# A change to a kernel

A Trainium2 kernel in Tile. Each change is traced through the code before it is run; then its result is given, and at the end why.

## The inputs

From the reference program:

~~~python
kernel_name = 'mk_flamingo_gated_d1_seqx_r4_b3d528'
~~~

The reference program's inputs, by name, type and shape:

~~~text
x: float32 [4, 512, 256]
ctx_1024: float32 [4, 512, 256]
g_xattn: float32 [1]
g_ffn: float32 [1]
L0_xattn_W_kv: float32 [256, 512]
L0_xattn_W_q: float32 [256, 256]
L0_xattn_W_proj: float32 [256, 256]
L0_xattn_b_proj: float32 [256]
L0_ffn_gate_w: float32 [8, 256]
L0_ffn_w_up: float32 [8, 768, 256]
L0_ffn_w_down: float32 [8, 256, 384]
L0_ffn_sg_gate: float32 [384, 256]
L0_ffn_sg_up: float32 [384, 256]
L0_ffn_sg_down: float32 [256, 384]
~~~

## The kernel

This version passes the check below. Parts that the changes do not touch are left out, as marked.

~~~python
from contextlib import ExitStack
from itertools import islice
import concourse.bass as bass
import concourse.tile as tile
from concourse import mybir
from concourse.masks import make_identity
from concourse._compat import with_exitstack
F32 = mybir.dt.float32
FR = mybir.dt.float32r
BF = mybir.dt.bfloat16
I32 = mybir.dt.int32
U32 = mybir.dt.uint32
AF = mybir.ActivationFunctionType
ALU = mybir.AluOpType
AX = mybir.AxisListType
ENG = mybir.EngineType
PSUM = bass.MemoryType.PSUM
DRAM = bass.MemoryType.DRAM
P = 128
B, S, D = 4, 512, 256
H, HD = 16, 16
NT = S // P
GH = 4
NG = H // GH
E, F = 8, 384
N = B * S
RG = N + P
ROWS = E * RG + P
NSLOT = (2 * N) // P + E - 1
# ... lines 30 to 45 stand in the diff
    ctx: ExitStack,
    tc: tile.TileContext,
    x: bass.AP,
    memT: bass.AP,
    g_x: bass.AP,
    g_f: bass.AP,
    wkv: bass.AP,
    wq: bass.AP,
    wp: bass.AP,
    bp: bass.AP,
    gateT: bass.AP,
    upT: bass.AP,
    dnT: bass.AP,
    sguT: bass.AP,
    sdT: bass.AP,
    out: bass.AP,
):
    nc = tc.nc
    class Light:
        def __init__(self, n=0):
            self.n = n
    class InOrder:
        def __init__(self, eng):
            self.eng = eng
        def __getattr__(self, name):
            f = getattr(self.eng, name)
# ... lines 72 to 77 left out
    acts, vecs, gps = InOrder(nc.scalar), InOrder(nc.vector), InOrder(nc.gpsimd)
    const = ctx.enter_context(tc.tile_pool(name="const", bufs=1))
    dram = ctx.enter_context(tc.tile_pool(name="dram", bufs=1, space=DRAM))
    psum = ctx.enter_context(tc.tile_pool(name="psum", bufs=2, space=PSUM))
    def bank(tag, name):
        return psum.tile([P, 512], F32, tag=tag, name=name, bufs=NB[tag])
    def split(hi, lo, src, spare=None):
        if spare is not None:
            scalar.copy(spare, src)
        scalar.copy(hi, src)
        if spare is not None:
            nc.gpsimd.tensor_tensor(lo, spare, hi.bitcast(F32), ALU.subtract)
        else:
            vector.tensor_tensor(lo, src, hi.bitcast(F32), ALU.subtract)
    def part(hi, lo, src, eng, act=None):
        (act or scalar).copy(hi, src)
        eng.tensor_tensor(lo, src, hi.bitcast(F32), ALU.subtract)
    def mm3(ps, lh, ll, rh, rl, n, pause=0):
# ... lines 96 to 102 left out
    def run(*gens):
        for g in gens:
            for _ in g:
                pass
    def chain(*gens):
        for g in gens:
            yield from g
    def idle(n):
        for _ in range(n):
            yield
    shx = ctx.enter_context(ExitStack())
    shp = shx.enter_context(tc.tile_pool(name="shp", bufs=1, side="right"))
    late = ExitStack()
    lp1 = late.enter_context(tc.tile_pool(name="lp1", bufs=1, side="right"))
    att = ExitStack()
    aw = att.enter_context(tc.tile_pool(name="aw", bufs=1))
    ap2 = att.enter_context(tc.tile_pool(name="ap2", bufs=2))
# ... lines 120 to 123 left out
    WU = 2 * 2 * F
    WD = 3 * D
    sh = shp.tile([P, WU + WD], FR, name="sh")
    sl = shp.tile([P, WU + WD], FR, name="sl")
    wh = aw.tile([P, 2, 3 * D], FR, name="wh")
    wl = aw.tile([P, 2, 3 * D], FR, name="wl")
    ph = lp1.tile([P, 2, D], FR, name="ph")
    pl = lp1.tile([P, 2, D], FR, name="pl")
    gh = lp1.tile([P, 2, E], FR, name="gh")
    gl = lp1.tile([P, 2, E], FR, name="gl")
    tg = const.tile([P, 2], F32, name="tg")
    tgx = tg[:, 0:1]
    tgf = tg[:, 1:2]
    tgb = lp1.tile([P, D], F32, name="tgb")
# ... lines 138 to 145 stand in the diff
    wait = mybir.DependencyInfo(mybir.DependencyClass.Sync, mybir.DependencyReason.DATA)
    def load_x(b):
        xt = lp1.tile([P, NT, D], F32, tag="xt", name=f"xt_{b}", bufs=3)
        for i in range(2):
            InOrder(nc.sync).dma_start(
                out=xt[:, 2 * i : 2 * i + 2, :], in_=x[b, i * HT : (i + 1) * HT].rearrange("(t p) d -> p t d", p=P)
            )
        xin[b] = xt
    def load_c(b):
        ch = aw.tile([P, 2, S], FR, tag="ch", name=f"ch_{b}")
        cl = aw.tile([P, 2, S], FR, tag="cl", name=f"cl_{b}")
        ct = aw.tile([P, 2, S], F32, tag="ct", name=f"ct_{b}")
        InOrder(nc.sync).dma_start(out=ct, in_=memT[b].rearrange("(c p) n -> p c n", p=P))
        cin[b] = ch, cl, ct
    def load_w(src, nm, eng=None):
        w = src.shape[1]
# ... lines 162 to 168 stand in the diff
            vecs.bn_stats(st[:, t, :], xs(t))
            if t:
                vecs.bn_aggr(mv[:, t - 1, :], st[:, t - 1, :])
            yield Light()
        vecs.bn_aggr(mv[:, NT - 1, :], st[:, NT - 1, :])
# ... lines 174 to 179 stand in the diff
        early[nm] = h, y
    def layernorm(xs, outs, nm, vec, pool):
        st = lp1.tile([P, NT, 6], F32, tag="ln_st", name=f"lnst_{nm}", bufs=2)
        mv = lp1.tile([P, NT, 2], F32, tag="ln_mv", name=f"lnmv_{nm}", bufs=LNB)
        for t in range(NT):
            vec.bn_stats(st[:, t, :], xs(t))
            vec.bn_aggr(mv[:, t, :], st[:, t, :])
        y = lp1.tile([P, NT], F32, tag="ln_y", name=f"lny_{nm}", bufs=LNB)
        pool.tensor_scalar(y, mv[:, :, 1], 1e-5, None, ALU.add)
        pool.tensor_tensor(y, y, mhalf.to_broadcast([P, NT]), ALU.pow)
        yield
        for t in range(NT):
            vec.tensor_scalar(outs(t), xs(t), mv[:, t, 0:1], y[:, t : t + 1], ALU.subtract, ALU.mult)
    def spare(nm, on):
        return ap2.tile([P, S], F32, tag="spare", name=f"spare_{nm}", bufs=3) if on else None
    def halves_of(hi, lo, src, nm, relief):
        if relief == 2:
            sp = spare(nm, True)
            acts.copy(sp, src)
            nc.gpsimd.tensor_copy(hi, sp)
            nc.gpsimd.tensor_tensor(lo, sp, hi.bitcast(F32), ALU.subtract)
            yield
        elif relief:
            sp = spare(nm, True)
            acts.copy(sp, src)
            acts.copy(hi, src)
            nc.gpsimd.tensor_tensor(lo, sp, hi.bitcast(F32), ALU.subtract)
            yield
        else:
# ... lines 209 to 224 stand in the diff
    for i in range(3):
        qst.append(aw.tile([P, 2, 2, S], FR, name=f"qst{i}"))
        kst.append(aw.tile([P, 2, S], FR, name=f"kst{i}"))
    def fill_stacks(i, eng):
        eng.memset(qst[i].bitcast(F32), 0.0)
        eng.memset(kst[i].bitcast(F32), 1.0)
    def fill_vext(i):
        gps.memset(vext[i][:, :, :, HD:32], 0.0)
        gps.memset(vext[i][:, :, :, HD : HD + 1], 1.0)
    def prep_c(b):
        ch, cl, ct = cin[b]
        for c in range(2):
            part(ch[:, c], cl[:, c], ct[:, c], nc.gpsimd, acts)
            yield Light()
# ... lines 239 to 247 stand in the diff
            yield Light(D_XN if t == NT - 1 else 0)
# ... lines 249 to 254 stand in the diff
        tl = aw.tile([P, 2, S], FR, tag="tl", name=f"tl_{b}")
        xtt[b] = th, tl
        yield from transposed(lambda t, c: xn[:, t, c * P : (c + 1) * P], th, tl, f"x{b}")
        yield D_LO
    def values(b):
        ch, cl, _ = cin[b]
        for t in range(NT):
            ps = bank("ms", f"v_{b}_{t}")
            yield from mm3(
# ... lines 264 to 271 left out
            acts.copy(vext[b % 2][:, t, :, 0:HD], ps[:, 0:D].rearrange("p (h d) -> p h d", d=HD))
            yield
    def heads(n, sides=(1, 0), pinned=None, queue=None):
        b, j = n // 2, n % 2
        for side in sides:
            hi, lo = cin[b][:2] if side else xtt[b]
            ps = bank("ms" if n else "st", f"p_{n}_{side}")
            c0 = side * D + j * P
            yield from mm3(
# ... lines 281 to 283 left out
                lambda c: hi[:, c, :],
                lambda c: lo[:, c, :],
# ... lines 286 to 288 left out
            hl = ap2.tile([P, 2, S], FR, tag="hl", name=f"hl_{n}_{side}")
            if pinned:
                part(hl[:, 0, :], hl[:, 1, :], ps, *pinned)
            else:
                yield from halves_of(hl[:, 0, :], hl[:, 1, :], ps, f"h{n}_{side}", RH[side] if n > 1 else 0)
            dd = dram.tile([8, 48, S], F32, name=f"dd_{n}_{side}")
# ... lines 295 to 297 left out
            written.add((n, side))
            yield
    def stack(gg, sides=(1, 0), queue=None):
# ... lines 301 to 303 left out
        for side in sides:
            src = dds[n, side][o : o + GH].rearrange("(i t) r n -> t r i n", t=2)
            for t in range(2):
                r = slice(64 * t, 64 * t + 48)
                (queue or nc.sync).dma_start(out=k[r] if side else q[r, :, t, :], in_=src[t])
    def maxima(groups):
        def finish(gg, mx):
            mps = bank("ms", f"mt_{gg}")
            tensor.transpose(mps[0 : GH * NT, 0:P], mx.rearrange("p h t -> p (h t)"), ident)
            mt = ap2.tile([GH * NT, P], FR, tag="mt", name=f"mtn_{gg}")
            acts.activation(mt, mps[0 : GH * NT, 0:P], AF.Copy, scale=-1.0)
            nc.sync.dma_start(out=qst[gg % 3].bitcast(F32)[P - 1 : P], in_=mt.bitcast(F32))
# ... lines 316 to 335 left out
        for _ in range(D_MT):
            yield
        finish(*prev)
    def exact(gg):
# ... lines 340 to 342 left out
            attns[b] = (lp1 if b % 2 else aw).tile([P, NT, D], F32, tag="attn", name=f"attn_{b}")
# ... lines 344 to 354 left out
        for kt in range(NT):
            et = ap2.tile([P, GH, S], F32, tag="et", name=f"et_{gg}_{kt}")
            for i in range(GH):
                u = NT * kt + i
                if gg > 0 and u == D_AVS:
                    state["avs"]()
                if gg > 0 and u == D_FIN:
                    state["fin"]()
                more = gg == B * NG - 1 or (gg == B * NG - 2 and kt >= 2)
                ps = bank("mx" if more and i % 2 else "st", f"st_{gg}_{kt}_{i}")
# ... lines 365 to 367 left out
                acts.activation(et[:, i, :], ps, AF.Exp, scale=0.25)
                if i == 1:
# ... lines 370 to 373 left out
                    elif gg > 0:
                        state["av"]()
# ... lines 376 to 379 left out
        def copy_av():
            av_s = ap2.tile([P, S], F32, tag="avs", name=f"avs_{gg}", bufs=1)
            acts.copy(av_s, av)
            state["av_s"] = av_s
        def fin():
            attn = attns[b]
            av_s = state["av_s"]
# ... lines 387 to 391 left out
            vecs.reciprocal(rc, pv[:, :, HD])
            vecs.tensor_tensor(
                attn[:, :, g * 64 : (g + 1) * 64].rearrange("p t (h d) -> p t h d", d=HD),
                pv[:, :, 0:HD].rearrange("p (t h) d -> p t h d", t=NT),
                rc.rearrange("p (t h) -> p t h", t=NT).unsqueeze(3).to_broadcast([P, NT, GH, HD]),
                ALU.mult,
            )
        state["av"] = last_av
# ... lines 400 to 413 stand in the diff
                ps[:, 0:D],
                lambda c: ah[:, c, t * P : (t + 1) * P],
                lambda c: al[:, c, t * P : (t + 1) * P],
# ... lines 417 to 441 stand in the diff
            lambda c: gh[:, c, :],
            lambda c: gl[:, c, :],
# ... lines 444 to 477 stand in the diff
                ALU.is_equal,
            )
        mb = lp1.tile([P, NT, E], BF, tag="mb", name=f"mb_{b}")
        small.tensor_tensor(mb, oh[:, :, 0, :], oh[:, :, 1, :], ALU.add)
        for t in range(NT):
            i = b * NT + t
            small.tensor_tensor(macc[:, i + 1, :], macc[:, i, :], mb[:, t, :], ALU.add)
        small.tensor_scalar(sm[:, 2, :], sm[:, 1, :], 1.0, None, ALU.add)
        yield Light(D_RK)
        rp = bank("ms", f"rk_{b}")
        tensor.matmul(rp[:, 0 : NT * E], tri, mb.rearrange("p t e -> p (t e)"), start=True, stop=False)
        tensor.matmul(
            rp[:, 0 : NT * E],
            ones_bf,
            macc[:, b * NT : (b + 1) * NT, :].rearrange("p t e -> p (t e)"),
            start=False,
# ... lines 494 to 516 stand in the diff
                    out=rows_d,
                    out_offset=bass.IndirectOffsetOnAxis(ap=di[:, t, c : c + 1].bitcast(U32), axis=0),
                    in_=ent[:, t, c, :],
                    in_offset=None,
                    bounds_check=ROWS - 1,
                    oob_is_err=True,
                )
                tc.add_manual_dep(i.ins, state["pad"].ins.name, wait, reason="rows are filled once the pads lie there")
                tc.declare_no_dep(i.ins, group="rows", reason="no two scatters write the same row")
                tc.add_to_no_dep_group("rows", i.ins)
                scatters.append(i)
    def slot_table():
# ... lines 529 to 556 stand in the diff
    vecs.memset(ones_bf, 1.0)
    ones_w = lp1.tile([P, S], BF, tag="ls", name="ones_w")
    vecs.memset(ones_w, 1.0)
    ps = bank("ms", "warm")
    for _ in range(WARM):
        tensor.matmul(ps[:, 0:P], ones_bf, ones_bf, start=True, stop=True)
    load_x(0)
# ... lines 564 to 570 left out
    sync.dma_start(out=tg[:, 0:1], in_=g_x.rearrange("(o c) -> o c", o=1).to_broadcast([P, 1]))
    sync.dma_start(out=tg[:, 1:2], in_=g_f.rearrange("(o c) -> o c", o=1).to_broadcast([P, 1]))
    sync.dma_start(out=tgb, in_=bp.rearrange("(o c) -> o c", o=1).to_broadcast([P, D]))
    fill_stacks(0, gps)
    xt = xin[0]
    xn = aw.tile([P, NT, D], F32, tag="xn", name="xn_0")
    ln = layernorm(lambda t: xt[:, t, :], lambda t: xn[:, t, :], "a0", vecs, gps)
    next(ln)
    part(wh[:, :, wk], wl[:, :, wk], stk, vecs, acts)
    run(ln)
    ch, cl, ct = cin[0]
    for c in range(2):
        part(ch[:, c], cl[:, c], ct[:, c], gps, acts)
    part(wh[:, :, wq_], wl[:, :, wq_], stq, vecs, acts)
    th = aw.tile([P, 2, S], FR, tag="th", name="th_0")
    tl = aw.tile([P, 2, S], FR, tag="tl", name="tl_0")
    xtt[0] = th, tl
    for c in range(2):
        ps = bank("ms", f"tp_x0_{c}")
        for t in range(NT):
            tensor.transpose(ps[:, t * P : (t + 1) * P], xn[:, t, c * P : (c + 1) * P], ident)
        part(th[:, c], tl[:, c], ps, vecs, acts)
    run(heads(0, (1,), (vecs, acts), sync), heads(0, (0,), (vecs, acts), sync))
    stack(0, (1, 0), sync)
    ps = bank("ms", "warm")
    for _ in range(WARM2):
        tensor.matmul(ps, ones_bf, ones_w, start=True, stop=True)
    fill_stacks(1, gps)
    acts.activation(tg, tg, AF.Tanh)
    part(wh[:, :, wv], wl[:, :, wv], stv, vecs, acts)
    vecs.tensor_scalar(tgb, tgb, tgx, None, ALU.mult)
    run(moments(lambda t: xin[1][:, t, :], "a1"))
# ... lines 603 to 607 left out
    run(moments(lambda t: xin[2][:, t, :], "a2"))
# ... lines 609 to 616 left out
    slots = lp1.tile([1, NSLOT, E], F32, name="slots")
    gps.iota(
        slots, pattern=[[1, NSLOT], [0, E]], base=0, channel_multiplier=0, allow_small_or_imprecise_dtypes=True
# ... lines 620 to 622 left out
    def rest_of_start():
        stp, stg = load_w(wp, "p"), load_w(gateT, "g")
# ... lines 625 to 642 left out
    def shared_weights():
        pieces = [(sguT, c * P, k * F, F) for c in range(2) for k in range(2)]
# ... lines 645 to 647 left out
        for src, r, c, w in pieces + [(None, 0, 0, 0)]:
            if src is not None:
                st = ap2.tile([P, F], F32, tag="sst", name=f"sst_{o}")
# ... lines 651 to 658 left out
    class Turns:
        def __init__(self):
            self.now, self.open, self.chains, self.credit = 0, None, [], 0
        def add(self, *gens, first=False):
            c = [chain(*gens), self.now, first]
            self.chains.insert(0 if first else len(self.chains), c)
            return c
        def turn(self, rest=False):
            self.now += 1
            self.credit = min(self.credit + RATE, CAP)
            due = [c for c in self.chains if c[1] <= self.now and (c[2] or not rest)]
            if self.open:
                due = [self.open]
            while due and self.credit > 0:
                self.credit -= self.take(due.pop(0))
                if self.open:
                    break
        def take(self, c):
            r = next(c[0], "end")
            light = isinstance(r, Light)
            if light:
                r = r.n
            self.open = c if r is True else None
            if isinstance(r, str):
                self.chains.remove(c)
            else:
                c[1] = self.now + 1 + (0 if r is True else r or 0)
            return COST if light else 1
        def finish(self, c):
            while c in self.chains:
                self.take(self.open or c)
    turns = Turns()
    first = turns.add(values(0), heads(1))
    m = maxima(range(B * NG))
    for k in range(LEAD):
        next(m)
        turns.turn()
    turns.finish(first)
    load_c(1)
    stack(2)
    posts = [post(b) for b in range(B)]
    pending = []
    def until(u):
        while turns.now < u:
            yield Light(u - turns.now - 1)
    later = [g for b in range(B - 1) for g in (until(LEAD + NG * NT * NT * (b + 1) + D_SIDE), posts[b])]
    side = turns.add(rest_of_start(), shared_weights(), *later)
    for gg in range(B * NG):
        b, g = gg // NG, gg % NG
        if g == 0:
            if b + 1 < B:
                pc = turns.add(prep_c(b + 1), first=True)
                u = LEAD + NT * NT * gg
                px = turns.add(prep_x(b + 1), heads(2 * b + 2), first=True)
                pv = turns.add(until(u + U_V), values(b + 1), until(u + U_H), heads(2 * b + 3))
        for k, _ in enumerate(exact(gg)):
            next(m, None)
            turns.turn(REST[k % NT])
            if pending and (pending[0] // 2, 0) in written:
                stack(pending.pop(0))
        if g == 3:
            if b + 1 < B:
                turns.finish(pc)
                turns.finish(px)
                turns.finish(pv)
            if b + 1 == B:
                turns.finish(side)
            if b + 2 < B:
                load_c(b + 2)
                if b:
                    load_x(b + 2)
        if gg + 3 < B * NG:
            pending.append(gg + 3)
    class Item:
        pass
# ... lines 734 to 746 stand in the diff
                def w(t, c):
                    o = (2 * c + k) * F + f * P
                    return t[:, o : o + P]
                run(mm3(
                    ps[:, k * HT : (k + 1) * HT],
                    lambda c: w(sh, c),
                    lambda c: w(sl, c),
                    lambda c: it.xs[:, 0, c, :],
# ... lines 755 to 772 stand in the diff
                yp[:, 0:D],
                lambda f: it.fh[:, f, t * P : (t + 1) * P],
                lambda f: it.fl[:, f, t * P : (t + 1) * P],
                lambda f: sh[:, WU + f * D : WU + (f + 1) * D],
# ... lines 777 to 787 stand in the diff
        it.nm = f"r{s}"
        def load_():
            r0 = nc.values_load(meta[0:1, s : s + 1], engines=[ENG.SP], min_val=0, max_val=ROWS - P, skip_runtime_bounds_check_because="slot_table() keeps it in range")
            it.ent = fp.tile([P, 2], F32, tag="ent", name=f"ent_{it.nm}", bufs=6)
            i = nc.sync.dma_start(out=it.ent, in_=rows_d[bass.ds(r0, P), :])
            for j in scatters:
                tc.add_manual_dep(i.ins, j.ins.name, wait, reason="the list is complete")
            it.xg = fp.tile([P, D], F32, tag="xg", name=f"xg_{it.nm}", bufs=3)
            nc.gpsimd.indirect_dma_start(
# ... lines 797 to 799 left out
                in_offset=bass.IndirectOffsetOnAxis(ap=it.ent[:, 0:1].bitcast(U32), axis=0),
                bounds_check=RG - 1,
                oob_is_err=True,
            )
        def expert():
            it.e = nc.values_load(
                meta[0:1, NSLOT + s : NSLOT + s + 1],
# ... lines 807 to 809 left out
                skip_runtime_bounds_check_because="slot_table() keeps it in range",
            )
        def turn():
            tp = bank("ms", f"xt_{it.nm}")
            for c in range(2):
                tensor.transpose(tp[:, c * P : (c + 1) * P], it.xg[:, c * P : (c + 1) * P], ident)
            it.gx = shp.tile([P, 2, D], FR, tag="xs", name=f"gx_{it.nm}", bufs=2)
            split(it.gx[:, 0, :], it.gx[:, 1, :], tp[:, 0:D])
        def dyn(w, o, n):
            return w[:, bass.ds(it.e, 1), o : o + n].rearrange("p a f -> p (a f)")
        it.load = load_
        it.expert = expert
        it.turn = turn
        it.xh = lambda c: it.gx[:, 0, c * P : (c + 1) * P]
# ... lines 824 to 830 stand in the diff
            scalar.activation(y0, yp[:, D : 2 * D], AF.Copy, scale=it.ent[:, 1:2])
            vector.scalar_tensor_tensor(ys, yp[:, 0:D], it.ent[:, 1:2], y0, ALU.mult, ALU.add)
            nc.gpsimd.indirect_dma_start(
                out=out,
                out_offset=bass.IndirectOffsetOnAxis(ap=it.ent[:, 0:1].bitcast(U32), axis=0),
                in_=ys,
                in_offset=None,
                bounds_check=RG - 1,
                oob_is_err=True,
                compute_op=ALU.add,
            )
        it.store = store
        return it
    def up(it):
        gp = bank("mx", f"g_{it.nm}")
        upp = bank("st", f"u_{it.nm}")
        for ps, k in ((gp, 0), (upp, 1)):
            run(mm3(ps[:, 0:F], it.xh, it.xl, lambda c: it.uh(c, k), lambda c: it.ul(c, k), 2))
        it.gu = gp, upp
    def gate(it):
        gp, upp = it.gu
        sg = fp.tile([P, F], F32, tag="sg", name=f"sg_{it.nm}")
        scalar.activation(sg, gp[:, 0:F], AF.Silu)
        it.hh = fp.tile([P, F], F32, tag="hh", name=f"hh_{it.nm}")
        vector.tensor_tensor(it.hh, sg, upp[:, 0:F], ALU.mult)
    def turn_h(it):
        tp = bank("ms", f"h_{it.nm}")
        for f in range(3):
            tensor.transpose(tp[:, f * P : (f + 1) * P], it.hh[:, f * P : (f + 1) * P], ident)
        it.fh = fp.tile([P, F], FR, tag="fh", name=f"fh_{it.nm}")
        it.fl = fp.tile([P, F], FR, tag="fl", name=f"fl_{it.nm}")
        split(it.fh, it.fl, tp[:, 0:F])
    def down(it):
        yp = bank("av", f"y_{it.nm}")
        for f in range(3):
            fs = slice(f * P, (f + 1) * P)
            tensor.matmul(yp, it.fh[:, fs], it.dw(f, 2), start=(f == 0), stop=(f == 2))
            if f < 2:
                tensor.matmul(yp[:, 0:D], it.fl[:, fs], it.dw(f, 1), start=False, stop=False)
                if f == 1:
# ... lines 871 to 883 stand in the diff
    ew = ctx.enter_context(tc.tile_pool(name="ew", bufs=1, reuse_waits="tile"))
# ... lines 885 to 909 stand in the diff
            f = {"up": up, "gate": gate, "turn_h": turn_h, "down": down}.get(what)
            if f is None:
# ... lines 912 to 950 stand in the diff
                ("turn_h", 0),
                ("load", 3),
                ("turn", 2),
                ("up", 1),
                ("gate", 1),
                ("expert", 2),
                ("down", 0),
            ):
                if i + k < hi:
                    routed(what, i + k)
    slots_of(0, FEW)
    rows = nc.values_load(meta[0:1, 2 * NSLOT : 2 * NSLOT + 1], min_val=0, max_val=NSLOT, skip_runtime_bounds_check_because="slot_table() keeps it in range")
    with tc.If(rows > FEW):
        slots_of(FEW, NSLOT)
def layout(inputs):
    import numpy as np
    n = {k: np.asarray(v) for k, v in inputs.items()}
    return {
# ... lines 969 to 977 left out
        "upT": n["L0_ffn_w_up"].transpose(2, 0, 1),
        "dnT": n["L0_ffn_w_down"].transpose(0, 2, 1),
# ... lines 980 to 982 left out
def kernel(**inputs):
    import numpy as np
    import concourse.bacc as bacc
    from concourse.bass_utils import run_bass_kernel_spmd
    nc = bacc.Bacc("TRN2", target_bir_lowering=False, num_devices=1)
    arrays, args = {}, []
    for name, a in layout(inputs).items():
        a = np.ascontiguousarray(a)
        arrays[f"in_{name}_dram"] = a
        args.append(nc.dram_tensor(f"in_{name}_dram", a.shape, mybir.dt.from_np(a.dtype), kind="ExternalInput").ap())
    args.append(nc.dram_tensor("out_0_dram", (RG, D), F32, kind="ExternalOutput").ap())
# ... lines 994 to 996 left out
    return r.results[0]["out_0_dram"][:N].reshape(B, S, D)
~~~

## The check

Each version is built for the chip and then run in the instruction-level simulator with its race detector on. The run must end, and the outputs must be finite and agree with the reference within bounds. A version can fail by a data race, a semaphore race, a deadlock, NaN or inf, wrong values, a read of memory that it has not written, or a refusal by the build. The simulator fills memory that was never written with NaN and refuses most reads of bytes that still belong to an earlier tile. Tile gives a tile its slot at its first write; tiles of one tag take their slots in the order in which the code first writes them, while other ready work may be reordered; a deadlock over slots is found when the kernel is built.

## Change 1, to the kernel above

~~~diff
--- before.py
+++ after.py
@@ -30,16 +30,17 @@
 HT = S // 2
 NB = {"mx": 2, "st": 3, "av": 1, "ms": 2}
 LEAD = 25
-STG = 5
+STG = 3
+SHARED = (0, 1, 3, 2)
 RC = (0, 0)
 RH = (1, 0)
-TAIL = [2, 0, 2, 2, 2, 2, 1, 0, 0, 0, 0, 0, 1, 1, 1, 1, 1, 1, 0, 1, 1]
 TURN = 3
 LNB = 4
 WARM = 60
 WARM2 = 40
 D_POW, D_XN, D_LO, D_RK, D_MT, D_AVS, D_FIN, D_SIDE, D_LT, D_SW, U_V, U_H, RATE, COST, CAP = 2, 1, 3, 4, 2, 3, 5, 6, 2, 2, 34, 46, 1.1, 0.4, 1.5
 REST = (0, 0, 0, 0)
+D_CV = 0
 FEW = (2 * N) // P + E // 2
 @with_exitstack
 def kernel_body(
@@ -138,8 +139,7 @@
     meta = const.tile([1, 2 * NSLOT + 1], I32, name="meta")
     rows_d = dram.tile([ROWS, 2], F32, name="rows_d")
     xn_d = dram.tile([RG, D], F32, name="xn_d")
-    xt_d = [dram.tile([P, 2, 2, S], F32, name=f"xt_d{b}") for b in range(B)]
-    x1_d = [dram.tile([P, NT, D], F32, name=f"x1_d{b}") for b in range(B)]
+    xt_d = [dram.tile([P, 2, 2, S], F32, name=f"xt_d{b}") for b in range(B - 1)]
     state, early, written = {}, {}, set()
     xin, cin, xtt, attns, dds = {}, {}, {}, {}, {}
     scatters = []
@@ -162,7 +162,7 @@
         st = ap2.tile([P, 2, D], F32, tag="spare", name=f"w_{nm}", bufs=3)
         InOrder(eng or nc.sync).dma_start(out=st[:, :, :w], in_=src.rearrange("(c p) f -> p c f", p=P))
         return st[:, :, :w]
-    def moments(xs, nm):
+    def moments(xs, nm, plain=False):
         st = lp1.tile([P, NT, 6], F32, tag="ln_st", name=f"lnst_{nm}", bufs=2)
         mv = lp1.tile([P, NT, 2], F32, tag="ln_mv", name=f"lnmv_{nm}", bufs=LNB)
         for t in range(NT):
@@ -174,6 +174,9 @@
         y = lp1.tile([P, NT], F32, tag="ln_y", name=f"lny_{nm}", bufs=LNB)
         gps.tensor_scalar(y, mv[:, :, 1], 1e-5, None, ALU.add)
         gps.tensor_tensor(y, y, mhalf.to_broadcast([P, NT]), ALU.pow)
+        if plain:
+            early[nm] = mv, y
+            return
         h = lp1.tile([P, NT], F32, tag="ln_h", name=f"lnh_{nm}", bufs=LNB)
         gps.tensor_tensor(h, mv[:, :, 0], y, ALU.mult)
         gps.tensor_scalar(h, h, -1.0, None, ALU.mult)
@@ -209,16 +212,21 @@
             acts.copy(hi, src)
             yield True
             vecs.tensor_tensor(lo, src, hi.bitcast(F32), ALU.subtract)
-    def transposed(src, hi, lo, nm, paced=True):
+    def transposed(src, hi, lo, nm, both=False):
+        banks = []
         for c in range(2):
             ps = bank("ms", f"tp_{nm}_{c}")
             for t in range(NT):
                 tensor.transpose(ps[:, t * P : (t + 1) * P], src(t, c), ident)
-            if paced:
+            if both:
+                acts.copy(hi[:, c, :], ps)
+                banks.append(ps)
+            else:
                 yield from halves_of(hi[:, c, :], lo[:, c, :], ps, f"{nm}_{c}", RC[c])
-            else:
-                split(hi[:, c, :], lo[:, c, :], ps)
-                yield
+        if both:
+            yield True
+            for c in range(2):
+                vecs.tensor_tensor(lo[:, c, :], banks[c], hi[:, c, :].bitcast(F32), ALU.subtract)
     vext, qst, kst = [], [], []
     for i in range(2):
         vext.append(aw.tile([P, NT, H, 32], F32, name=f"vext{i}"))
@@ -239,9 +247,6 @@
     def shift(b):
         gps.tensor_tensor(xin[b], xin[b], tgb.unsqueeze(1).to_broadcast([P, NT, D]), ALU.add)
     def norm(xs, outs, nm):
-        if nm not in early:
-            yield from moments(xs, nm)
-            yield Light(D_POW)
         h, y = early[nm]
         for t in range(NT):
             acts.activation(outs(t), xs(t), AF.Identity, bias=h[:, t : t + 1], scale=y[:, t : t + 1])
@@ -249,6 +254,9 @@
     def prep_x(b):
         xt = xin[b]
         xn = aw.tile([P, NT, D], F32, tag="xn", name=f"xn_{b}")
+        if f"a{b}" not in early:
+            yield from moments(lambda t: xt[:, t, :], f"a{b}")
+            yield Light(D_POW)
         yield from norm(lambda t: xt[:, t, :], lambda t: xn[:, t, :], f"a{b}")
         nc.gpsimd.tensor_tensor(xt, xt, tgb.unsqueeze(1).to_broadcast([P, NT, D]), ALU.add)
         th = aw.tile([P, 2, S], FR, tag="th", name=f"th_{b}")
@@ -400,14 +408,15 @@
         state["avs"] = copy_av
         state["fin"] = fin
     def post(b):
-        relief = b < B - 1
-        acts_, vecs_ = (acts, vecs) if relief else (scalar, vector)
+        last = b == B - 1
         attn = attns[b]
         x1 = xin[b]
         ah = lp1.tile([P, 2, S], FR, tag="ah", name=f"ah_{b}")
         al = lp1.tile([P, 2, S], FR, tag="al", name=f"al_{b}")
-        yield from transposed(lambda t, c: attn[:, t, c * P : (c + 1) * P], ah, al, f"o{b}", relief)
-        yield D_LO
+        yield from transposed(lambda t, c: attn[:, t, c * P : (c + 1) * P], ah, al, f"o{b}", last)
+        yield Light(D_LO)
+        rt = lp1.tile([P, NT, D], F32, tag="rt", name=f"rt_{b}")
+        mo = moments(lambda t: x1[:, t, :], f"f{b}", last)
         for t in range(NT):
             ps = bank("ms", f"o_{b}_{t}")
             yield from mm3(
@@ -417,25 +426,33 @@
                 lambda c: ph[:, c, :],
                 lambda c: pl[:, c, :],
                 2,
-                3,
+                0 if last else 3,
             )
-            vecs_.scalar_tensor_tensor(x1[:, t, :], ps[:, 0:D], tgx, x1[:, t, :], ALU.mult, ALU.add)
+            vecs.scalar_tensor_tensor(x1[:, t, :], ps[:, 0:D], tgx, x1[:, t, :], ALU.mult, ALU.add)
+            if last:
+                next(mo)
             yield
-        nc.sync.dma_start(out=x1_d[b], in_=x1)
-        rt = lp1.tile([P, NT, D], F32, tag="rt", name=f"rt_{b}")
-        if relief:
+        nc.sync.dma_start(out=out[b * S : (b + 1) * S, :].rearrange("(t p) d -> p t d", p=P), in_=x1)
+        yield from mo
+        yield Light(D_POW)
+        if last:
+            mv, y = early[f"f{b}"]
+            for t in range(NT):
+                vecs.tensor_scalar(rt[:, t, :], x1[:, t, :], mv[:, t, 0:1], y[:, t : t + 1], ALU.subtract, ALU.mult)
+                if t % 2:
+                    yield Light()
+        else:
             yield from norm(lambda t: x1[:, t, :], lambda t: rt[:, t, :], f"f{b}")
-        else:
-            run(layernorm(lambda t: x1[:, t, :], lambda t: rt[:, t, :], f"f{b}", vector, nc.gpsimd))
         nc.sync.dma_start(out=xn_d[b * S : (b + 1) * S, :].rearrange("(t p) d -> p t d", p=P), in_=rt)
         ent = lp1.tile([P, NT, 2, 2], F32, tag="ent", name=f"ent_{b}")
         nc.gpsimd.iota(ent.bitcast(I32)[:, :, :, 0], pattern=[[P, NT], [0, 2]], base=b * S, channel_multiplier=1)
-        if not relief:
-            yield
         xh = lp1.tile([P, 2, 2, S], FR, tag="xh", name=f"xh_{b}")
-        yield from transposed(lambda t, c: rt[:, t, c * P : (c + 1) * P], xh[:, 0], xh[:, 1], f"f{b}", relief)
-        nc.sync.dma_start(out=xt_d[b], in_=xh.bitcast(F32))
-        yield D_LO
+        yield from transposed(lambda t, c: rt[:, t, c * P : (c + 1) * P], xh[:, 0], xh[:, 1], f"f{b}", last)
+        if last:
+            state["xh"] = xh
+        else:
+            nc.sync.dma_start(out=xt_d[b], in_=xh.bitcast(F32))
+        yield Light(D_LO)
         ps = bank("ms", f"lg_{b}")
         yield from mm3(
             ps[0:E, :],
@@ -444,34 +461,34 @@
             lambda c: xh[:, 0, c, :],
             lambda c: xh[:, 1, c, :],
             2,
-            2,
+            0 if last else 2,
         )
         ls = lp1.tile([E, S], F32, tag="ls", name=f"ls_{b}")
-        acts_.copy(ls, ps[0:E, :])
-        yield D_LT
+        acts.copy(ls, ps[0:E, :])
+        yield Light(D_LT)
         lt = bank("ms", f"lt_{b}")
         for t in range(NT):
             tensor.transpose(lt[:, t * E : (t + 1) * E], ls[:, t * P : (t + 1) * P], ident[0:E, 0:E])
         lg = lp1.tile([P, NT, E], F32, tag="lg", name=f"lgs_{b}")
-        vecs_.tensor_copy(lg.rearrange("p t e -> p (t e)"), lt[:, 0 : NT * E])
-        small = nc.gpsimd if relief else vector
+        vecs.tensor_copy(lg.rearrange("p t e -> p (t e)"), lt[:, 0 : NT * E])
+        small = vecs if last else nc.gpsimd
         v8 = lp1.tile([P, NT, 8], F32, tag="v8", name=f"v8_{b}")
         i8 = lp1.tile([P, NT, 8], U32, tag="i8", name=f"i8_{b}")
         for t in range(NT):
-            vecs_.max(v8[:, t, :], lg[:, t, :])
+            vecs.max(v8[:, t, :], lg[:, t, :])
         yield Light()
         for t in range(NT):
-            vecs_.max_index(i8[:, t, :], v8[:, t, :], lg[:, t, :])
+            vecs.max_index(i8[:, t, :], v8[:, t, :], lg[:, t, :])
         sm = lp1.tile([P, 3, NT], F32, tag="sm", name=f"sm_{b}")
         small.tensor_tensor(sm[:, 0, :], v8[:, :, 1], v8[:, :, 0], ALU.subtract)
         yield Light()
         ix = lp1.tile([P, NT, 2], F32, tag="ix", name=f"ix_{b}")
-        vecs_.tensor_copy(ix, i8[:, :, 0:2])
-        acts_.activation(sm[:, 1, :], sm[:, 0, :], AF.Exp)
+        vecs.tensor_copy(ix, i8[:, :, 0:2])
+        acts.activation(sm[:, 1, :], sm[:, 0, :], AF.Exp)
         yield Light()
         oh = lp1.tile([P, NT, 2, E], F32, tag="oh", name=f"oh_{b}")
         for c in range(2):
-            vecs_.tensor_tensor(
+            vecs.tensor_tensor(
                 oh[:, :, c, :],
                 iota8.unsqueeze(1).to_broadcast([P, NT, E]),
                 ix[:, :, c].unsqueeze(2).to_broadcast([P, NT, E]),
@@ -494,23 +511,23 @@
             stop=True,
         )
         rk = lp1.tile([P, NT, E], F32, tag="rk", name=f"rks_{b}")
-        vecs_.tensor_tensor(
+        vecs.tensor_tensor(
             rk,
             rp[:, 0 : NT * E].rearrange("p (t e) -> p t e", e=E),
             ebase.unsqueeze(1).to_broadcast([P, NT, E]),
             ALU.add,
         )
-        vecs_.reciprocal(sm[:, 0, :], sm[:, 2, :])
+        vecs.reciprocal(sm[:, 0, :], sm[:, 2, :])
         yield
         small.tensor_scalar(ent[:, :, 0, 1], sm[:, 0, :], tgf, None, ALU.mult)
         small.tensor_tensor(ent[:, :, 1, 1], ent[:, :, 0, 1], sm[:, 1, :], ALU.mult)
-        vecs_.tensor_tensor(oh, oh, rk.unsqueeze(2).to_broadcast([P, NT, 2, E]), ALU.mult)
+        vecs.tensor_tensor(oh, oh, rk.unsqueeze(2).to_broadcast([P, NT, 2, E]), ALU.mult)
         yield Light()
         df = lp1.tile([P, NT, 2], F32, tag="df", name=f"df_{b}")
-        vecs_.tensor_reduce(df, oh, AX.X, ALU.add)
+        vecs.tensor_reduce(df, oh, AX.X, ALU.add)
         yield Light()
         di = lp1.tile([P, NT, 2], I32, tag="di", name=f"di_{b}")
-        vecs_.tensor_copy(di, df)
+        vecs.tensor_copy(di, df)
         for t in range(NT):
             for c in range(2):
                 i = nc.gpsimd.indirect_dma_start(
@@ -529,28 +546,28 @@
         cp = bank("ms", "cnt")
         tensor.matmul(cp[:, 0:E], ones_bf, macc[:, B * NT, :], start=True, stop=True)
         ci = lp1.tile([1, E], I32, name="ci")
-        vector.tensor_scalar(ci, cp[0:1, 0:E], float(P - 1), None, ALU.add)
+        vecs.tensor_scalar(ci, cp[0:1, 0:E], float(P - 1), None, ALU.add)
         cj = lp1.tile([1, E], I32, name="cj")
-        vector.tensor_scalar(cj, ci, 7, None, ALU.logical_shift_right)
+        vecs.tensor_scalar(cj, ci, 7, None, ALU.logical_shift_right)
         nt = lp1.tile([1, E], F32, name="nt")
-        vector.tensor_copy(nt, cj)
+        vecs.tensor_copy(nt, cj)
         cum = lp1.tile([1, E], F32, name="cum")
-        vector.tensor_copy(cum, nt)
+        vecs.tensor_copy(cum, nt)
         for e in range(1, E):
-            vector.tensor_tensor(cum[:, e : e + 1], cum[:, e - 1 : e], nt[:, e : e + 1], ALU.add)
+            vecs.tensor_tensor(cum[:, e : e + 1], cum[:, e - 1 : e], nt[:, e : e + 1], ALU.add)
         done = lp1.tile([1, NSLOT, E], F32, name="done")
-        vector.tensor_tensor(done, cum.unsqueeze(1).to_broadcast([1, NSLOT, E]), slots, ALU.is_le)
+        vecs.tensor_tensor(done, cum.unsqueeze(1).to_broadcast([1, NSLOT, E]), slots, ALU.is_le)
         es = lp1.tile([1, NSLOT], F32, name="es")
-        vector.tensor_reduce(es, done, AX.X, ALU.add)
-        vector.tensor_tensor(done, done, nt.unsqueeze(1).to_broadcast([1, NSLOT, E]), ALU.mult)
+        vecs.tensor_reduce(es, done, AX.X, ALU.add)
+        vecs.tensor_tensor(done, done, nt.unsqueeze(1).to_broadcast([1, NSLOT, E]), ALU.mult)
         sb = lp1.tile([1, NSLOT], F32, name="sb")
-        vector.tensor_reduce(sb, done, AX.X, ALU.add)
-        vector.tensor_tensor(sb, slots[:, :, 0], sb, ALU.subtract)
-        vector.tensor_scalar(sb, sb, float(P), None, ALU.mult)
-        vector.scalar_tensor_tensor(sb, es, float(RG), sb, ALU.mult, ALU.add)
-        vector.tensor_scalar(meta[:, 0:NSLOT], sb, float(E * RG), None, ALU.min)
-        vector.tensor_copy(meta[:, 2 * NSLOT : 2 * NSLOT + 1], cum[:, E - 1 : E])
-        vector.tensor_scalar(meta[:, NSLOT : 2 * NSLOT], es, float(E - 1), None, ALU.min)
+        vecs.tensor_reduce(sb, done, AX.X, ALU.add)
+        vecs.tensor_tensor(sb, slots[:, :, 0], sb, ALU.subtract)
+        vecs.tensor_scalar(sb, sb, float(P), None, ALU.mult)
+        vecs.scalar_tensor_tensor(sb, es, float(RG), sb, ALU.mult, ALU.add)
+        vecs.tensor_scalar(meta[:, 0:NSLOT], sb, float(E * RG), None, ALU.min)
+        vecs.tensor_copy(meta[:, 2 * NSLOT : 2 * NSLOT + 1], cum[:, E - 1 : E])
+        vecs.tensor_scalar(meta[:, NSLOT : 2 * NSLOT], es, float(E - 1), None, ALU.min)
         yield
     wk, wv, wq_ = slice(D, 2 * D), slice(2 * D, 3 * D), slice(0, D)
     ones_bf = const.tile([P, P], BF, name="ones_bf")
@@ -734,13 +751,15 @@
     def half_item(b, h):
         it = Item()
         it.nm = f"{b}{h}"
+        it.direct = b == B - 1
         it.ps = {}
         tok = slice(h * HT, (h + 1) * HT)
         def load_():
-            it.xs = shp.tile([P, 2, 2, HT], FR, tag="xs", name=f"xs_{it.nm}", bufs=2)
-            nc.sync.dma_start(out=it.xs.bitcast(F32), in_=xt_d[b][:, :, :, tok])
-            it.x1 = shp.tile([P, 2, D], F32, tag="x1s", name=f"x1s_{it.nm}", bufs=2)
-            nc.sync.dma_start(out=it.x1, in_=x1_d[b][:, 2 * h : 2 * h + 2, :])
+            if it.direct:
+                it.xs = state["xh"][:, :, :, tok]
+            else:
+                it.xs = shp.tile([P, 2, 2, HT], FR, tag="xs", name=f"xs_{it.nm}", bufs=2)
+                nc.sync.dma_start(out=it.xs.bitcast(F32), in_=xt_d[b][:, :, :, tok])
         def up_(f):
             ps = bank("st", f"gu_{it.nm}_{f}")
             for k in range(2):
@@ -755,18 +774,20 @@
                     lambda c: it.xs[:, 1, c, :],
                     2,
                 ))
+                if k == 0:
+                    yield
             it.ps[f] = ps
         def gate_(f):
             ps = it.ps.pop(f)
+            sg = fp.tile([P, HT], F32, tag="sg", name=f"sg_{it.nm}_{f}")
+            acts.activation(sg, ps[:, 0:HT], AF.Silu)
+            it.hh = fp.tile([P, HT], F32, tag="hh", name=f"hh_{it.nm}_{f}")
+            vecs.tensor_tensor(it.hh, sg, ps[:, HT : 2 * HT], ALU.mult)
+        def parts_(f):
             if f == 0:
                 it.fh = fp.tile([P, 3, HT], FR, tag="fh", name=f"fh_{it.nm}")
                 it.fl = fp.tile([P, 3, HT], FR, tag="fl", name=f"fl_{it.nm}")
-            sg = fp.tile([P, HT], F32, tag="sg", name=f"sg_{it.nm}_{f}")
-            scalar.activation(sg, ps[:, 0:HT], AF.Silu)
-            hh = fp.tile([P, HT], F32, tag="hh", name=f"hh_{it.nm}_{f}")
-            vector.tensor_tensor(hh, sg, ps[:, HT : 2 * HT], ALU.mult)
-            scalar.copy(it.fh[:, f, :], hh)
-            vector.tensor_tensor(it.fl[:, f, :], hh, it.fh[:, f, :].bitcast(F32), ALU.subtract)
+            part(it.fh[:, f, :], it.fl[:, f, :], it.hh, vecs, acts)
         def down_(t):
             yp = bank("mx", f"ys_{it.nm}_{t}")
             run(mm3(
@@ -777,11 +798,15 @@
                 lambda f: sl[:, WU + f * D : WU + (f + 1) * D],
                 3,
             ))
-            vector.scalar_tensor_tensor(it.x1[:, t, :], yp[:, 0:D], tgf, it.x1[:, t, :], ALU.mult, ALU.add)
+            if t == 0:
+                it.y = shp.tile([P, 2, D], F32, tag="x1s", name=f"y_{it.nm}", bufs=2)
+            acts.activation(it.y[:, t, :], yp[:, 0:D], AF.Copy, scale=tgf)
             if t == 1:
                 o = b * S + h * HT
-                nc.sync.dma_start(out=out[o : o + HT, :].rearrange("(t p) d -> p t d", p=P), in_=it.x1)
-        it.load, it.up, it.gate, it.down = load_, up_, gate_, down_
+                nc.gpsimd.dma_start(
+                    out=out[o : o + HT, :].rearrange("(t p) d -> p t d", p=P), in_=it.y, accum_op=ALU.add
+                )
+        it.load, it.up, it.gate, it.parts, it.down = load_, up_, gate_, parts_, down_
         return it
     def routed_item(s):
         it = Item()
@@ -824,7 +849,7 @@
         it.xl = lambda c: it.gx[:, 1, c * P : (c + 1) * P]
         it.uh = lambda c, k: dyn(uh, (2 * c + k) * F, F)
         it.ul = lambda c, k: dyn(ul, (2 * c + k) * F, F)
-        it.dw = lambda f, n: dw[:, bass.ds(it.e, 1), f, 0:n, :].rearrange("p a n d -> p (a n d)")
+        it.dw = lambda f, n: state["dw"][:, bass.ds(it.e, 1), f, 0:n, :].rearrange("p a n d -> p (a n d)")
         def store(yp):
             yy = shp.tile([P, 2, D], F32, tag="x1s", name=f"yy_{it.nm}", bufs=2)
             y0, ys = yy[:, 0, :], yy[:, 1, :]
@@ -871,13 +896,13 @@
                     fs = slice(2 * P, 3 * P)
                     tensor.matmul(yp[:, 0:D], it.fl[:, fs], it.dw(2, 1), start=False, stop=False)
         it.store(yp)
-    halves = [half_item(b, h) for b in range(B) for h in range(2)]
+    halves = [half_item(b, h) for b in SHARED for h in range(2)]
     items = [routed_item(s) for s in range(NSLOT)]
     halves[0].load()
     halves[1].load()
-    halves[0].up(0)
+    run(halves[0].up(0))
     state["av"]()
-    halves[0].up(1)
+    run(halves[0].up(1))
     state["avs"]()
     state["fin"]()
     att.close()
@@ -885,25 +910,44 @@
     fp = ctx.enter_context(tc.tile_pool(name="fp", bufs=2, reuse_waits="tile"))
     uh = ew.tile([P, E, WU], FR, name="uh")
     ul = ew.tile([P, E, WU], FR, name="ul")
-    def pieces(kind):
-        for e in range(E):
-            for o in range(0, WU, F) if kind == "up" else range(3):
-                st = fp.tile([P, F], F32, tag="stg", name=f"st_{kind}{e}_{o}", bufs=STG)
-                state["turn"] = (state.get("turn", 0) + 1) % TURN
-                eng = nc.gpsimd if state["turn"] == 0 else vector
+    staged = []
+    def stage(kind, e, c):
+        st = fp.tile([P, 2 * F], F32, tag="stg", name=f"st_{kind}{e}{c}", bufs=STG)
+        if kind == "up":
+            nc.sync.dma_start(out=st, in_=upT[c * P : (c + 1) * P, e, :])
+        else:
+            nc.sync.dma_start(
+                out=st.rearrange("p (f d) -> p f d", d=D), in_=dnT[e].rearrange("(f p) d -> p f d", p=P)
+            )
+        staged.append(st)
+    def convert(kinds):
+        todo = list(kinds)
+        n = 0
+        for i in range(STG - 1):
+            stage(*todo[i])
+        for i, (kind, e, c) in enumerate(todo):
+            yield Light(D_CV)
+            if i + STG - 1 < len(todo):
+                if todo[i + STG - 1][0] == "down":
+                    yield from until_dw()
+                stage(*todo[i + STG - 1])
+            st = staged[i]
+            for k in range(2 if kind == "up" else 3):
+                w = F if kind == "up" else D
+                src = st[:, k * w : (k + 1) * w]
                 if kind == "up":
-                    c, k = o // (2 * F), o % (2 * F)
-                    nc.sync.dma_start(out=st, in_=upT[c * P : (c + 1) * P, e, k : k + F])
-                    part(uh[:, e, o : o + F], ul[:, e, o : o + F], st, eng)
+                    o = (2 * c + k) * F
+                    hi, lo = uh[:, e, o : o + F], ul[:, e, o : o + F]
                 else:
-                    nc.sync.dma_start(out=st[:, :D], in_=dnT[e, o * P : (o + 1) * P, :])
-                    part(dw[:, e, o, 0, :], dw[:, e, o, 1, :], st[:, :D], eng)
-                yield
-    halves[0].gate(0)
-    halves[0].gate(1)
-    tail = chain(posts[B - 1], slot_table())
-    conv = pieces("up")
-    done = set()
+                    hi, lo = state["dw"][:, e, k, 0, :], state["dw"][:, e, k, 1, :]
+                acts.copy(hi, src)
+                yield Light()
+                n += 1
+                eng = nc.gpsimd if n % TURN == 0 and not state.get("busy") else vecs
+                eng.tensor_tensor(lo, src, hi.bitcast(F32), ALU.subtract)
+    def until_dw():
+        while "dw" not in state:
+            yield Light()
     def routed(what, j):
         if 0 <= j < len(items) and (what, j) not in done:
             done.add((what, j))
@@ -912,39 +956,53 @@
                 getattr(items[j], what)()
             else:
                 f(items[j])
+    done = set()
+    def first_slots():
+        for k in range(3):
+            routed("load", k)
+            yield Light()
+    halves[0].gate(0)
+    turns.credit = 0
+    last = turns.add(posts[B - 1], slot_table(), first_slots(), first=True)
+    ups = [("up", e, c) for e in range(E) for c in range(2)]
+    conv = turns.add(convert(ups + [("down", e, 0) for e in range(E)]))
     units = []
     for i in range(len(halves) + 1):
         if i < len(halves):
             units += [(i, "up", f) for f in range(3)]
         if i:
             units += [(i - 1, "down", t) for t in range(2)]
-    for step, (i, what, j) in enumerate(units[2:]):
+    direct = [i for i, it in enumerate(halves) if it.direct]
+    halves[0].parts(0)
+    halves[0].gate(1)
+    behind = 0, 1
+    for i, what, j in units[2:]:
         it = halves[i]
         if what == "up":
-            it.up(j)
+            if j == 0 and it.direct:
+                while "xh" not in state:
+                    turns.take(turns.open or last)
+            if j == 0 and i > 1 and it.direct:
+                it.load()
+            for _ in it.up(j):
+                turns.turn()
+            halves[behind[0]].parts(behind[1])
             it.gate(j)
-            if j == 0 and i >= 1 and i + 1 < len(halves):
+            behind = i, j
+            if j == 0 and i >= 1 and i + 1 < len(halves) and not halves[i + 1].direct:
                 halves[i + 1].load()
         else:
             it.down(j)
-        for _ in range(TAIL[step] if step < len(TAIL) else 0):
-            with tc.high_priority():
-                next(tail, None)
-        if step == len(TAIL):
-            run(tail)
+        turns.turn()
+        if (i, what, j) == (direct[-1], "up", 2):
+            turns.finish(last)
             late.close()
             dwp = ctx.enter_context(tc.tile_pool(name="dwp", bufs=1, reuse_waits="tile", side="right"))
-            dw = dwp.tile([P, E, 3, 2, D], FR, name="dw")
-            conv = chain(conv, pieces("down"))
-            with tc.high_priority():
-                for k in range(3):
-                    routed("load", k)
+            state["dw"] = dwp.tile([P, E, 3, 2, D], FR, name="dw")
         if (i, what, j) == (len(halves) - 1, "up", 2):
             routed("expert", 0)
             routed("turn", 0)
-        for _ in islice(conv, 2):
-            pass
-    run(conv)
+    turns.finish(conv)
     def slots_of(lo, hi):
         for i in range(lo - 3, hi):
             for what, k in (
~~~

### Trace

1. The diff, in order.
- Constants: `STG` 5 to 3, `SHARED = (0, 1, 3, 2)`, `TAIL` removed, `D_CV` added.
- DRAM: `x1_d` removed, `xt_d` shortened to B-1 = 3 tiles.
- `moments` gains `plain`. `transposed` gains `both`, holding two "ms" banks. `norm` loses its own moments, and `prep_x` gains them.
- `post`: the last batch uses the in-order wrappers, x1 goes to `out`, the last `xh` is kept in `state`, and pauses change.
- `slot_table`: `vector` becomes `vecs`.
- `half_item`: `direct`, a generator `up_`, `gate_` split into `gate_` and `parts_`, and a `down_` writing `it.y` (tag "x1s") with an accumulating DMA into `out`.
- `routed_item`: dw comes through `state["dw"]`.
- `halves` follows SHARED. `pieces` becomes `stage`/`convert`, tag "stg" [P, 768].
- The main loop is driven by `turns`, with `behind` naming the half and piece whose parts are due.

2. Shortened `xt_d`. Does any half still index batch 3? `load_` reads `xt_d[b]` only when `it.direct` is false, that is b != 3. `post(3)` stores `state["xh"] = xh` instead. Indices 0, 1, 2 exist. Closed by `if it.direct`.

3. Moments for every user of `norm`. For b < 3, `post` runs `yield from mo`, which ends in `early[nm] = h, y`, before `norm`. `prep_x` computes a{b} when absent. For the last batch `next(mo)` is called four times, each after x1[:, t] is updated; the first call runs bn_stats at t = 0 and the fourth at t = 3. `yield from mo` then does the last bn_aggr and the pow, giving `(mv, y)`, and the consumer subtracts the mean and multiplies by y. The values agree.

4. `both` in `transposed`. Can two held banks block? "ms" has 2 bufs. c = 0 and c = 1 take both, ACT copies each, and then the two subtracts read them. No third "ms" tile is first written between: `yield True` makes `self.open` this chain, the up units use "st", and down uses "mx". Both reads are issued before the next "ms" bank, so no cycle forms.

5. Writes to `out`. Rows b*S onward are written from x1, then a half does `accum_op=ALU.add`, then routed scatters add. The Trainium skill's DMA page warns that an accumulate reads its destination and writes it later, so an earlier DMA on the same bytes must be waited for by semaphore. Is x1's write traced first? Posts 0 to 2 finish in `turns.finish(side)`. Batch 3's write precedes `xh` in `post`, and the direct half waits on `while "xh" not in state`. So program order puts the plain write first each time, and Tile adds the waits from access history on `out`. Accumulate from the gpsimd queue is legal, since that page ties it to SWDGE.

6. Order of halves: index 0, 1 = b0; 2, 3 = b1; 4, 5 = b3; 6, 7 = b2. `direct` = [4, 5]. Loads: 0 and 1 up front; at i=1 load 2; at i=2 load 3; at i=3 half 4 is direct, so it is skipped; at i=4 its own `load()`, with 5 skipped; at i=5 its own load and load 6; at i=6 load 7. Each `it.xs` exists before its up. The last `xh` reads of half 5 are issued in (5, up, 2), before `late.close()`, and its slot is released after its readers.

7. Staging. STG - 1 = 2 tiles are staged first; at i, tile i+2 is staged while i and i+1 live: 3 slots, 3 bufs. Tile i-1's last readers were issued earlier. Up rows are 2F = 768 floats, down 3D = 768. 16 ups and 8 downs make 24; the last stage call is at i = 21. `until_dw` yields until `state["dw"]` exists, and `turns.finish(last)` ends before that assignment without needing conv to end.

8. Space. "stg" goes from 5*1536 = 7680 to 3*3072 = 9216 bytes, which is +1536. Printed tiles at the dw phase: uh and ul 98304; fp = 9216 + sg/hh 6144 + fh/fl 12288 + ent 192 + xg 3072 = 30912; shp = 18432 + 8192 + 4096 = 30720; dw 49152. The sum is 209088 against about 208 KiB, leaving about 3,700 for const. Printed const items (ones_bf 256, meta 316, tg 8) plus an identity of 512 are well inside that. Some const lines are left out, so the total is not exact, but nothing printed exceeds it.

9. The split of gate and parts. `it.hh` is one attribute. Does each `parts` run after its own gate, before the next gate on that half, and before the down that reads it?
- Start: gate(0), `halves[0].parts(0)` (allocates fh, fl), gate(1), `behind = 0, 1`.
- (0, up, 2): parts(0, 1), gate(2), behind = (0, 2).
- (1, up, 0): parts(0, 2), gate, behind = (1, 0). After (1, up, 2) come (0, down, 0) and (0, down, 1), with half 0's three pieces written.
- Middle: (4, up, 0) runs parts(3, 2), and half 3's downs come after (4, up, 2). Good.

10. Last trips. `units` is built with i from 0 to 8. For i = 7 it gives (7, up, 0), (7, up, 1), (7, up, 2), (6, down, 0), (6, down, 1); for i = 8 only (7, down, 0), (7, down, 1).
- (7, up, 0): parts(6, 2), gate(7, 0).
- (7, up, 1): parts(7, 0) allocates fh_21 and fl_21, then gate.
- (7, up, 2): parts(7, 1), gate(7, 2), behind = (7, 2).
- Is there a later call for piece 2? `halves[behind[0]].parts(behind[1])` stands only in the `if what == "up"` branch. The down branch is just `it.down(j)`. After the loop comes `turns.finish(conv)`. The block at (7, up, 2) calls only `routed("expert", 0)` and `routed("turn", 0)`. The `down_` lines contain no `parts`.

So fh_21[:, 2, :] and fl_21[:, 2, :] are never written.

11. Who reads them? `down_` calls mm3 with n = 3 over `it.fh[:, f, t * P : (t + 1) * P]` and the fl counterpart, so f = 2 is read at both t. Previously `gate_` wrote all three pieces itself. The slot of tag "fh" (bufs = 2) was last used by half 5, whose piece 2 is still in those bytes. The new tile took the slot at parts(7, 0), so the read meets bytes of an earlier tile and is refused. No other ready work fills them, because no instruction writing them exists.

12. Weighing. The missing parts(7, 2) is certain on every schedule. The space margin and the accumulates into `out` show no failure in the printed lines. The forecast is that building completes and the run stops at the first matmul of (7, down, 0) that takes piece 2 of fh or fl, a read of another tile's leftover data.

Verdict before the run: it reads memory that it has not written, or goes out of bounds (chance of passing: 3 in 100).

### Result

The version read memory that it had not written, or went out of bounds.

~~~text
RuntimeError: Attempt to read data for sbuf tensor fh_21_4482 (id: 428) accessed memory that's potentially conflicting with
  - fh_31_4277 (line 788, id: 403)
~~~

## Trying a fix

Steps 10 and 11 found this fault: `fh_21` in the message is the tile of the last half, index 7, and `fh_31_4277` is that of half 5, the slot's earlier tenant. A repair has to supply `parts(2)` of half 7 before its first `down`.

~~~diff
--- before.py
+++ after.py
@@ -1001,4 +1001,5 @@
             state["dw"] = dwp.tile([P, E, 3, 2, D], FR, name="dw")
         if (i, what, j) == (len(halves) - 1, "up", 2):
+            it.parts(j)
             routed("expert", 0)
             routed("turn", 0)
~~~

At (7, up, 2) `it` is half 7 and `j` is 2, so `it.hh` is that of its last gate and all three pieces stand before (7, down, 0). Every other half still gets its piece 2 from the next half's `up`. No tile is added; the two in-order writes depend only on work already issued. The routed part after the fault has not yet been run under this change, and a value or ordering fault there is the remaining risk. Chance of passing: 88 in 100.

The patched version passed the check.

The run confirms that half 7's piece 2 was the missing write and that the routed part the forecast doubted passes in the simulator; the patched version was not run on a chip. `it.parts(j)` is a cure and leaves the split in place. It issues the piece ahead of half 6's two `down` units; just before `it.down(j)` at (7, down, 0) would do as well.

## Why change 1 failed

The deciding rule is that most reads of a tile's bytes that still belong to an earlier tile are refused, so those bytes must be written through the tile itself before they are read; it comes from the check's text and its message. Before the change `gate_` itself wrote `it.fh[:, f, :]` and `it.fl[:, f, :]`, so no piece depended on a later unit.

A chip would be harmed (not run): by the code, half 5's leftover piece would enter the matmuls, giving wrong shared-expert sums for the last 256 tokens of batch 2.

The trace in hindsight. Step 10 decided it: it ran the last units by hand and found no call for the last piece. Recounted: 24 staged items with the last stage call at i = 21, four `next(mo)` calls, the sum 209088 and the remainder of about 3,700.

The program was built, so the space and slot-deadlock doubts of steps 4 and 8 are settled for the build. Step 8 lacked left-out const lines, as it said. Which matmul of the down unit stopped the run is not named by the message; `mm3` is partly left out. The ordering in step 5 is supported by the patched version's pass, in the simulator only.

To carry over. When a change defers a producer by one loop trip behind a "previous unit" variable, run the last trips by hand and check that the final deferred call is made before its first reader, in whichever branch follows.
